# Two graph mean-aggregation layers, then edge-aware attention, with normalisation

A Trainium2 kernel in raw Bass, and a series of changes to it. Each change is traced through the code, then its result is given.

Edges are handled in groups of 640, five per partition, in rings of five turns. In the two aggregation passes the Pool engine gathers source rows by indirect DMA into numbered slots, the Vector engine builds one-hot matrices from `dst_ids`, the Tensor engine multiplies the two into PSUM, and the Vector engine adds the sums to node rows block by block. In the same loops edge-attribute tiles are transposed and multiplied by We on the Tensor engine, copied out and stored by the Scalar engine, and read back for the attention pass. The sync engine loads indices, destinations and attributes. Explicit semaphores order the engines, several of them starting with credits that the Vector engine's `engine_nop` instructions supply.

## The inputs

The reference program's inputs, by name, type and shape:

~~~text
x: float32 [12500, 64]
src: int32 [400000]
dst: int32 [400000]
edge_attr_64: float32 [400000, 64]
L0_gnn_W1_l: float32 [64, 64]
L0_gnn_b1_l: float32 [64]
L0_gnn_W1_r: float32 [64, 64]
L0_gnn_W2_l: float32 [64, 64]
L0_gnn_b2_l: float32 [64]
L0_gnn_W2_r: float32 [64, 64]
L1_gnn_Wq: float32 [64, 64]
L1_gnn_bq: float32 [64]
L1_gnn_Wk: float32 [64, 64]
L1_gnn_bk: float32 [64]
L1_gnn_We: float32 [64, 64]
L1_gnn_be: float32 [64]
L1_gnn_Wv: float32 [64, 64]
L1_gnn_bv: float32 [64]
~~~

## The kernel

This version passes the check below. Parts that the changes do not touch are left out, as marked.

~~~python
from contextlib import ExitStack
import numpy as np
import concourse.bass as bass
from concourse import mybir
F32 = mybir.dt.float32
BF16 = mybir.dt.bfloat16
F16 = mybir.dt.float16
I32 = mybir.dt.int32
ALU = mybir.AluOpType
ACT = mybir.ActivationFunctionType
AX = mybir.AxisListType.X
ENG = mybir.EngineType
P = 128
D = 64
HEADS = 4
HD = D // HEADS
K = 5
SLOTS = 5
SPLIT = 3
ROW = SPLIT * D
PAIRS = -(-K // 2)
CH = 7
SUBS = 5
EE_A, EE_B = 3, 2
AHEAD = 2
SUM_SLOTS = SLOTS - 1
BEHIND = 2
FREE = SLOTS - 1
W = 10
NUMBERS = 4
PARTS = ((0, 3), (3, 5))
EPS = 1e-5
def program(nc, x, edges, dst, W1l, b1, W1r, W2l, b2, W2r, Wq, bq, Wk, bk, We, be, Wv, bv, edge_attr, out):
    N = x.shape[0]
    E = dst.shape[0]
    NB = -(-N // P)
    FULL = N // P
    REST = N - FULL * P
    GE = P * K
    G = E // GE
    TURNS = G // SLOTS
    BIG = TURNS // SUBS
    RING = SUBS * SLOTS
    CHUNKS = NB // CH
    WIDE = TURNS // 15 * 15
    ZEROED = NB // (BIG - 1)
    GC = TURNS
    GS = G - GC
    SUM_RING = SUBS * SUM_SLOTS
    ROWS = SUBS * W
    HALF = NB // 2
# ... lines 52 to 55 left out
    h_rows = nc.dram_tensor("h_rows", (NB * P, D), F32, kind="Internal").ap()
    kv_rows = nc.dram_tensor("kv_rows", (NB * P, 2 * D), F32, kind="Internal").ap()
    ee_rows = nc.dram_tensor("ee_rows", (G, P, K * D), F32, kind="Internal").ap()
    be_dram = nc.dram_tensor("be_dram", (SPLIT, D), BF16, kind="Internal").ap()
    span_dram = nc.dram_tensor("span_dram", (4, TURNS, SLOTS), I32, kind="Internal").ap()
    with ExitStack() as ctx:
        def sb(name, shape, dt):
            return ctx.enter_context(nc.sbuf_tensor(name, shape, dt))
        def psum(name, shape, dt=F32):
            return ctx.enter_context(nc.psum_tensor(name, shape, dt))
        def sem(name):
            return ctx.enter_context(nc.semaphore(name))
# ... lines 68 to 100 left out
        def as_hots(tile, first):
            return tile[:, first:first + K * P].rearrange("p (k n) -> p k n", k=K)
# ... lines 103 to 155 left out
        we2 = sb("we2", [P, 2 * D], F32)
        be_parts = sb("be_parts", [P, 2 * PAIRS, D], BF16)
        be_row = sb("be_row", [1, 2, D], F32)
        be_split = sb("be_split", [1, SPLIT, D], BF16)
        ones16 = sb("ones16", [P, P], BF16)
        unused = sb("unused", [P, 1], F32)
        zero = sb("zero", [P, 1], F32)
        zeros16 = sb("zeros16", [P, K * D], BF16)
        bias = sb("bias", [P, 2, D], F32)
        span = sb("span", [TURNS, 5, SLOTS], I32)
        dst_all = node_h[0:TURNS].rearrange("p b f -> p (b f)").bitcast(I32)[:, 0:SLOTS * GE].rearrange(
            "p (r e) -> p r e", r=SLOTS)
        later = node_h[0:1].rearrange("p b f -> p (b f)")
# ... lines 169 to 210 left out
        HALVES = ((0, 4), (4, CH))
        kvq_parts = [(0, 2, ps_kv[:, 0:512]), (2, 2, ps_kv[:, 512:1024]), (4, 2, ps_e[:]), (6, 1, ps_hot32[:])]
        assert sum(count for _, count, _ in kvq_parts) == CH
        def halves_of(banks):
            return [(first, end, bank[:, 0:(end - first) * P]) for (first, end), bank in zip(HALVES, banks)]
# ... lines 216 to 223 left out
        def two_use(kind, c, half):
            at = two_order.index((kind, c, half))
            first, end = HALVES[half]
            return at, two_banks[at % 3][:, 0:(end - first) * P]
# ... lines 228 to 246 left out
        def hold(engine):
            engine.nop(nofuse=True)
# ... lines 249 to 301 left out
        def counted_words(engine, turn, n):
            _, words = nc.values_load_multi_w_load_instructions(
                counted_table[0:1, bass.ds(turn, n)],
                engines=[engine], min_val=0, max_val=2**31 - 1,
                skip_runtime_bounds_check_because="any word is one of the table's, which are not negative")
            return [((w >> 15) & 127, (w >> 8) & 127, (w >> 1) & 127, w & 1) for w in words]
        def sum_words(engine, turn, ahead, n):
            _, words = nc.values_load_multi_w_load_instructions(
                sum_table[0:1, bass.ds(turn * SUM_SLOTS + (BEHIND + 1 - ahead), n)],
                engines=[engine], min_val=0, max_val=2**31 - 1,
                skip_runtime_bounds_check_because="any word is one of the table's, which are not negative")
            return [(w & 65535, (w >> 16) & 127, w >> 23) for w in words]
# ... lines 314 to 318 left out
            return [(w & 65535, (w >> 16) & 127, w >> 23) for w in words]
        tiles_at = {}
        for s in range(SUBS):
            for k in range(K):
                tiles_at.setdefault(3 * s + (1 if k < 2 else 2), []).append((s, k))
        copied_at = {3 * s + 4: s for s in range(SUBS)}
        beyond_at = {3 * s + SLOTS: s for s in range(SUBS)}
        first_rows = 3 * SUBS + 1
        spread = SUM_RING - 1 - first_rows
        blocks_at = {first_rows + i: (i * NB // spread, (i + 1) * NB // spread) for i in range(spread)}
        def block_at(b):
            return nc.s_assert_within(
                b, 0, NB - 1, skip_runtime_bounds_check_because="blocks come from destinations below N, by the table")
        def over_features(a):
            return a.rearrange("p (i o) -> p i o", o=1).to_broadcast([P, CH, D])
        @block.sync
        def _(sp):
            first_sources = PARTS[0][1] * SUM_SLOTS
            sp.dma_start(src_ids[:, 0:first_sources, :], edges_v[:, GC:GC + first_sources, 0:K]).then_inc(ids_in, 16)
            dst_v = dst.rearrange("(q r e) -> q r e", q=TURNS, r=SLOTS)
            for first, end in ((0, WIDE), (WIDE, TURNS)):
                sp.dma_start(dst_all[first:end], dst_v[first:end]).then_inc(dst_landed, 16)
            for i, w in enumerate((W1l, W1r, W2l, W2r, Wk, Wv, Wq, We, We)):
                sp.dma_start(w_in[:, i, :], w).then_inc(w_landed, 16)
            for i, b in enumerate((bk, bv, bq)):
                sp.dma_start(wkvq[D:D + 1, i * D:(i + 1) * D], b.rearrange("(o d) -> o d", o=1)).then_inc(w_landed, 16)
            sp.dma_start(be_row[:, 0, :], be.rearrange("(o d) -> o d", o=1)).then_inc(w_landed, 16)
            for i, b in enumerate((b1, b2)):
                sp.dma_start(bias[:, i, :], b.rearrange("(o d) -> o d", o=1).to_broadcast([P, D])).then_inc(w_landed, 16)
            def store_rows(d, view, tile, parts):
                with sp.Fori(0, CHUNKS) as c:
                    sp.wait_ge(d.ready, c * parts + parts)
                    sp.dma_start(view[:, bass.ds(c * CH, CH), :], tile[:, bass.ds(c * CH, CH), :]).then_inc(d.stored, 16)
            def load_sources(part, ring, landed, slots, first_group):
                sp.wait_ge(ids_in, 16 * landed)
                first, end = PARTS[part]
                sp.dma_start(src_ids[:, first * slots:end * slots, :],
                             edges_v[:, bass.ds(ring * (SUBS * slots) + (first_group + first * slots), (end - first) * slots), 0:K]).then_inc(ids_in, 16)
            def load_destinations(first, count):
                sp.dma_start(dst_ids[:, bass.ds(first * K, count * K)].rearrange("p (g k) -> p g k", g=count),
                             edges_v[:, bass.ds(first, count), K:2 * K]).then_inc(dst_in, 16)
            def load_edges(ring):
                load_destinations(ring * SUM_RING + GC, SUM_RING)
                load_destinations(ring * SUBS, SUBS)
                sp.dma_start(counted_src[:, bass.ds(ring * (SUBS * K), SUBS * K)].rearrange("p (g k) -> p g k", g=SUBS),
                             edges_v[:, bass.ds(ring * SUBS, SUBS), 0:K]).then_inc(dst_in, 16)
            def load_attr(e, per):
                sp.dma_start(attr[:, 0:per, 0:K * D], attr_v[:, bass.ds(e, per), :]).then_inc(attr_in, 16)
            def feed_sums(p, phase, first_e, per):
                def refill(j, T, ring, rings, following, sources):
                    if following:
                        e = first_e + (T * SUBS + j + 1) * per
                        sp.wait_ge(ee_turned, e)
                        load_attr(e, per)
                    for part, (_, end) in enumerate(PARTS):
                        if j + 1 == end:
                            sp.wait_ge(p.summed, (T * SUBS + end) * SUM_SLOTS + FREE)
                            if sources:
                                load_sources(part, ring, 2 * (phase * BIG + rings) + part, SUM_SLOTS, GC)
                if phase:
                    sp.wait_ge(ee_turned, first_e)
                load_attr(first_e, per)
                with sp.Fori(0, BIG - 2) as T:
                    if not phase:
                        sp.wait_ge(dst_in, T * (16 * 3) + 16 * 6)
                        load_edges(T + 2)
                    for j in range(SUBS):
                        refill(j, T, T + 1, T + 1, True, True)
                if not phase:
                    sp.wait_ge(dst_in, 16 * 3 * BIG)
                    sp.dma_start(dst_ids[:, G * K:].rearrange("p (g k) -> p g k", g=AHEAD), edges_v[:, 0:AHEAD, K:2 * K]).then_inc(dst_in, 16)
                for T in (BIG - 2, BIG - 1):
                    for j in range(SUBS):
                        refill(j, T, (T + 1) % BIG, T + 1, T * SUBS + j + 1 < TURNS, not (phase and T == BIG - 1))
                if phase:
                    for part in range(len(PARTS)):
                        load_sources(part, 0, 2 * (2 * BIG) + part, SLOTS, 0)
            def feed_attention(p):
                sp.wait_ge(ee_stored, 16 * 2 * BIG * len(PARTS))
                def products(t):
                    for part, (first, end) in enumerate(PARTS):
                        sp.wait_ge(p.message, t * SLOTS + end)
                        sp.dma_start(ee_in[:, first:end].rearrange("p u k f -> p u (k f)"),
                                     ee_v[:, bass.ds(t * SLOTS + first, end - first), :]).then_inc(p.ee[part], 16)
                products(0)
                with sp.Fori(0, BIG - 1) as T:
                    for j in range(SUBS):
                        products(T * SUBS + j + 1)
                        for part, (_, end) in enumerate(PARTS):
                            if j + 1 == end:
                                load_sources(part, T + 1, 2 * (2 * BIG + T + 1) + part, SLOTS, 0)
                with sp.Fori(TURNS - SUBS + 1, TURNS) as t:
                    products(t)
            load_edges(0)
            sp.wait_ge(be_ready, 1)
            sp.dma_start(be_dram.rearrange("s d -> (s d)").rearrange("(o f) -> o f", o=1), be_split[:].rearrange("o s d -> o (s d)")).then_inc(be_stored, 16)
            sp.wait_ge(be_stored, 16)
            for i in range(2 * PAIRS):
                sp.dma_start(be_parts[0:SPLIT, i, :], be_dram).then_inc(be_landed, 16)
            load_sources(1, 0, 1, SUM_SLOTS, GC)
            sp.wait_ge(dst_in, 16 * 3)
            load_edges(1)
            feed_sums(sum_x, 0, 0, EE_A)
            store_rows(d_one, h_rows_v, node_h[:, :, D:2 * D], 1)
            feed_sums(sum_h, 1, EE_A * TURNS, EE_B)
            store_rows(d_kvq, kv_rows_v, node_h, len(kvq_parts))
            feed_attention(att)
            with sp.Fori(0, CHUNKS - 1) as c:
                sp.wait_ge(d_end.normed, c + 1)
                sp.dma_start(out_full[:, bass.ds(c * CH, CH), :], node_x[:, bass.ds(c * CH, CH), D:2 * D]).then_inc(d_end.stored, 16)
            sp.wait_ge(d_end.normed, CHUNKS)
            sp.dma_start(out_full[:, (CHUNKS - 1) * CH:FULL, :], node_x[:, (CHUNKS - 1) * CH:FULL, D:2 * D]).then_inc(d_end.stored, 16)
# ... lines 431 to 433 left out
        def _(pool):
            nc.gpsimd.memset(ident[:], 0.0).then_inc(idents, 1)
            pool.wait_ge(idents, 1)
            nc.gpsimd.affine_select(out=ident[:], in_=ident[:], compare_op=ALU.not_equal, fill=1.0, base=0,
                                    pattern=[[-1, P]], channel_multiplier=1).then_inc(idents, 1)
# ... lines 439 to 445 left out
                           allow_small_or_imprecise_dtypes=True).then_inc(idents, 1)
            def gather(p, through, phase, table_rows, into, width):
                def row_gather(into_slot, ids, got):
                    nc.gpsimd.indirect_dma_start(
                        out=into_slot, out_offset=None, in_=table_rows, in_offset=bass.IndirectOffsetOnAxis(ap=ids, axis=0),
                    ).then_inc(got, 16)
                def beyond_windows(T, j):
                    skipped, _, _, some = counted_words(ENG.Pool, T * SUBS + j, 1)[0]
                    with pool.If(some):
                        pool.wait_ge(p.number, T * NUMBERS + NUMBERS)
                        pool.wait_ge(p.o_added, skipped * NB + 1)
                        hold(pool)
                        for k in range(K):
                            row_gather(into[:, SLOTS, k, 0:width], ring_src[:, j * K + k:j * K + k + 1], p.o_got)
                def ring(T, first_slots_free, slots):
                    for j in range(SUBS):
                        for part, (first, _) in enumerate(PARTS):
                            if j == first:
                                pool.wait_ge(ids_in, T * (16 * len(PARTS)) + 16 * (phase * BIG * len(PARTS) + part + 1))
                        for u in range(slots):
                            at = j * slots + u
                            if not (first_slots_free and at < SLOTS):
                                pool.wait_ge(through, T * (SUBS * slots) + at + 1)
                                hold(pool)
                            if phase < 2 and at in beyond_at:
                                if first_slots_free and at == min(beyond_at):
                                    pool.wait_ge(table_ready, 1)
                                beyond_windows(T, beyond_at[at])
                            for k in range(K):
                                row_gather(into[:, at % SLOTS, k, 0:width], src_ids[:, at, k:k + 1], p.got[at % SLOTS])
                if phase == 2:
                    with pool.Fori(0, BIG) as T:
                        ring(T, False, SLOTS)
                elif phase:
                    with pool.Fori(0, BIG) as T:
                        ring(T, False, SUM_SLOTS)
# ... lines 482 to 485 left out
            def scale(c, d):
                pool.wait_ge(d.rooted, c + 1)
                z = node_x[:, c * CH:(c + 1) * CH, D:2 * D]
                nc.gpsimd.tensor_tensor(z, z, over_features(std[:, c * CH:(c + 1) * CH]), ALU.mult).then_inc(d.normed, 1)
            def split_queries(c):
                raw, rest = raw_queries[:, c % 2], raw_queries[:, 2]
                into = node_q[:, c * CH:(c + 1) * CH, :]
                pool.wait_ge(d_kvq.read, c + 1)
                nc.gpsimd.tensor_copy(into[:, :, 0:D], raw).then_inc(split_step, 1)
                pool.wait_ge(split_step, 3 * c + 1)
                nc.gpsimd.tensor_tensor(rest, raw, into[:, :, 0:D], ALU.subtract).then_inc(split_step, 1)
                pool.wait_ge(split_step, 3 * c + 2)
                nc.gpsimd.tensor_copy(into[:, :, D:2 * D], rest).then_inc(split_step, 1)
                pool.wait_ge(split_step, 3 * c + 3)
                nc.gpsimd.tensor_tensor(into[:, :, 2 * D:], rest, into[:, :, D:2 * D], ALU.subtract).then_inc(split_done, 1)
# ... lines 501 to 514 left out
        def _(pe):
# ... lines 516 to 526 left out
            def sum_group(to, one_hots, u, done):
                for k in range(K):
                    mm = nc.tensor.matmul(to[:, 0:D + 1], one_hots[:, k, :], sum_rows[:, u, k, :],
                                          start=(k == 0), stop=(k == K - 1))
                mm.then_inc(done, 1)
            def turn_attr(i, e, landed):
                pe.wait_ge(attr_in, landed)
                pe.wait_ge(ee_copied, e + 1)
                for pair in range(PAIRS):
                    tp = nc.tensor.transpose(ps_t[:, pair * P:(pair + 1) * P], attr[:, i, pair * P:(pair + 1) * P], ident[:])
                tp.then_inc(ee_turned, 1)
            def edge_products(e):
                pe.wait_ge(ee_copied, e + 2)
                nc.tensor.matmul(ps_e[:, 0:PAIRS * P], ones16[:], be_parts[:].rearrange("p i d -> p (i d)"), start=True, stop=False)
                for pair in range(PAIRS):
                    mm = nc.tensor.matmul(ps_e[:, pair * P:(pair + 1) * P], attrT[:, pair, :], we2[:],
                                          start=False, stop=(pair == PAIRS - 1))
                mm.then_inc(ee_made, 1)
            def sum_pairs(p, phase, first_e, per, nodes, width, rows_there, there):
# ... lines 546 to 564 left out
                def sum_windows(T):
                    pe.wait_ge(p.row_hot, T + 1)
                    for to, one_hots in zip(ps_windows, row_hots):
                        for s in range(SUBS):
                            mm = nc.tensor.matmul(to[:, s, 0:width], one_hots[0:ROWS, s, :], rows[0:ROWS, 0:width], start=True, stop=True)
                    mm.then_inc(p.row_summed, 1)
                def sum_beyond(T, s):
                    skipped, _, _, some = counted_words(ENG.PE, T * SUBS + s, 1)[0]
                    with pe.If(some):
                        pe.wait_ge(p.o_got, skipped * (16 * K) + 16 * K)
                        hold(pe)
                        with pe.Fori(0, NB) as b:
                            n = skipped * NB + b
                            pe.wait_ge(p.o_added, n + 1)
                            pe.wait_ge(p.o_hot, n + 1)
                            hold(pe)
                            sum_group(ps_further, sum_hot_x, SLOTS, p.o_summed)
                with pe.Fori(0, BIG) as T:
                    for j in range(SUBS):
                        t = T * SUBS + j
                        words = sum_words(ENG.PE, t, 0, SUM_SLOTS)
                        for u in range(SUM_SLOTS):
                            at = j * SUM_SLOTS + u
                            before, first, more = words[u]
                            g = t * SUM_SLOTS + u
                            pe.wait_ge(p.got[at % SLOTS], (T * (SUM_RING // SLOTS) + at // SLOTS) * (16 * K) + 16 * K)
                            pe.wait_ge(p.hot, g + (1 if at % 2 else 2))
                            hold(pe)
                            sum_group(ps_main[at % 4], sum_hot[at % 4], at % SLOTS, p.summed)
# ... lines 594 to 600 left out
                                    pe.wait_ge(p.x_added, n + 1)
                                    pe.wait_ge(p.x_hot, n + 1)
                                    hold(pe)
                                    sum_group(ps_further, sum_hot_x, at % SLOTS, p.x_summed)
                            if at in beyond_at:
                                sum_beyond(T, beyond_at[at])
                            e = first_e + t * per + u
                            if 0 < u <= per:
                                edge_products(e - 1)
                            if u < per:
                                turn_attr(u, e, t * 16 + 16 * (phase * TURNS + 1))
                    sum_windows(T)
            def turn_blocks(nodes, c, first, end, bank, done, columns_of=slice(None)):
                for i in range(first, end):
                    tp = nc.tensor.transpose(bank[:, (i - first) * P:(i - first + 1) * P], nodes[:, c * CH + i, columns_of], ident[:])
                tp.then_inc(done, 1)
            def layer_one(d):
                def turn(c):
                    pe.wait_ge(d.meant, c + 1)
                    for half, (first, end, bank) in enumerate(one_banks[c % 2]):
                        if c >= 2:
                            pe.wait_ge(d.copied, 2 * (c - 2) + half + 1)
                        turn_blocks(node_x, c, first, end, bank, d.turned)
                def multiply(c):
                    to = one_products[c % 2]
                    pe.wait_ge(d.copied, 2 * c + 2)
                    if c >= 2:
                        pe.wait_ge(d.read, c - 1)
                    for i in range(CH):
                        mm = nc.tensor.matmul(to[:, i * D:(i + 1) * D], turned_rows[c % 2][:, i, :], w1[:], start=True, stop=True)
                    mm.then_inc(d.product, 1)
                turn(0)
                for c in range(CHUNKS):
                    if c + 1 < CHUNKS:
                        turn(c + 1)
                    multiply(c)
# ... lines 637 to 744 left out
        def _(act):
# ... lines 746 to 753 left out
            def copy_turned(bank, into, first, end):
                return nc.scalar.copy(into[:, first:end, :], bank.rearrange("p (i j) -> p i j", i=end - first))
            def layer_one(d):
                for c in range(CHUNKS):
                    for half, (first, end, bank) in enumerate(one_banks[c % 2]):
                        act.wait_ge(d.turned, 2 * c + half + 1)
                        copy_turned(bank, turned_rows[c % 2], first, end).then_inc(d.copied, 1)
            def square(c, d, into):
                act.wait_ge(d.centred, c + 1)
                nc.scalar.activation(into, node_x[:, c * CH:(c + 1) * CH, D:2 * D], ACT.Square).then_inc(d.squared, 1)
            def root(c, d):
                act.wait_ge(d.var, c + 1)
                nc.scalar.activation(std[:, c * CH:(c + 1) * CH], var[:, c * CH:(c + 1) * CH], ACT.Sqrt).then_inc(d.std, 1)
# ... lines 767 to 793 left out
            def edge_tiles(p, first_e, per, parts_before):
                def copy_counts(T, s):
                    if s == 0:
                        act.wait_ge(p.rows, T + 1)
                    act.wait_ge(p.counted, T * (SUBS * K) + (s + 2) * K)
                    for half, bank in enumerate(ps_counts):
                        copied = nc.scalar.copy(counts[:, half * HALF:(half + 1) * HALF, s * W:(s + 1) * W], bank.rearrange("p (b r) -> p b r", b=HALF))
                    copied.then_inc(p.copied, 1)
                def copy_tile(e):
                    act.wait_ge(ee_turned, e + 1)
                    act.wait_ge(ee_made, e + 1)
                    nc.scalar.copy(attrT[:], ps_t[:, 0:PAIRS * P].rearrange("p (i j) -> p i j", i=PAIRS)).then_inc(ee_copied, 1)
                def copy_products(e, into):
                    act.wait_ge(ee_made, e + 2)
                    hold(act)
                    return nc.scalar.copy(into, ps_e[:, 0:K * D].rearrange("p (o f) -> p o f", o=1))
                with act.Fori(0, BIG) as T:
                    for part, (first, end) in enumerate(PARTS):
                        for j in range(first, end):
                            for u in range(SUM_SLOTS):
                                at = j * SUM_SLOTS + u
                                e = first_e + (T * SUBS + j) * per + u
                                if at in copied_at:
                                    copy_counts(T, copied_at[at])
                                if 0 < u <= per:
                                    i = (j - first) * per + u - 1
                                    out_tile = copy_products(e - 1, ee_out[part][:, i:i + 1, :])
                                if u < per:
                                    copy_tile(e)
                        out_tile.then_inc(ee_parts, 1)
                        parts = T * len(PARTS) + parts_before + part + 1
                        act.wait_ge(ee_parts, parts)
                        nc.scalar.dma_start(ee_v[:, bass.ds(first_e + T * (SUBS * per) + first * per, (end - first) * per), :],
                                            ee_out[part][:, 0:(end - first) * per, :]).then_inc(ee_stored, 16)
                        act.wait_ge(ee_stored, parts * 16)
            edge_tiles(sum_x, 0, EE_A, 0)
            layer_one(d_one)
            edge_tiles(sum_h, EE_A * TURNS, EE_B, BIG * len(PARTS))
            nc.scalar.activation(unused[:], zero[:], ACT.Sqrt)
            layer_two(d_two, d_kvq)
            act.wait_ge(split_done, CHUNKS)
            p, x = att, extra
            def copy_hots(g, u, first):
                act.wait_ge(p.query, g)
                hold(act)
                nc.scalar.copy(q_block[:].rearrange("p (a f) -> p a f", a=1), node_q[:, bass.ds(block_at(first), 1), :])
                act.wait_ge(p.hot_t, g + 1)
                nc.scalar.copy(hotT, ps_hot[:, 0:K * P].rearrange("p (i j) -> p i j", i=K)).then_inc(p.hot_c, 1)
            def widen(u):
                nc.scalar.copy(hot32[:, u], hot[:, u])
            def extra_copies(word):
                before, first, more = word
                with act.If(more):
                    with act.Fori(0, more) as j:
                        n = before + j
                        act.wait_ge(x.query, n + 1)
                        hold(act)
                        nc.scalar.copy(q_block_x.rearrange("p (a f) -> p a f", a=1),
# ... lines 852 to 859 left out
            with act.Fori(0, TURNS) as t:
                words = group_words(ENG.Activation, t, 0, SLOTS + 1)
                for u in range(SLOTS):
                    g = t * SLOTS + u
                    following = (u + 1) % SLOTS
                    copy_hots(g + 1, following, words[u + 1][1])
                    act.wait_ge(p.clipped, g + 1)
                    nc.scalar.activation(weight, clipped[:], ACT.Exp).then_inc(p.weight, 1)
                    widen(following)
# ... lines 869 to 876 left out
        def _(dve):
            v = nc.vector
            class Steps:
                def __init__(self, s, base=0):
                    self.s, self.base, self.n = s, base, 0
                def link(self, ins):
                    ins.then_inc(self.s, 1)
                    self.n += 1
                    dve.wait_ge(self.s, self.base + self.n)
            st = Steps(setup)
            v.engine_nop().then_inc(att.scored, 1)
            for s in (ee_copied, ee_made, sum_x.x_added, sum_h.x_added):
                v.engine_nop().then_inc(s, 1)
            v.engine_nop().then_inc(extra.added, 1)
            v.engine_nop().then_inc(extra.query, 1)
            for p in (sum_x, sum_h):
                for _ in range(FREE):
                    v.engine_nop().then_inc(p.summed, 1)
                for _ in range(K):
                    v.engine_nop().then_inc(p.counted, 1)
                for one in (p.copied, p.rows, p.o_added):
                    v.engine_nop().then_inc(one, 1)
            for _ in range(SLOTS - 1):
                v.engine_nop().then_inc(att.message, 1)
            v.memset(node_x[:, FULL, :], 0.0).then_inc(consts, 1)
            v.memset(node_x[:, 0:FULL, 0:D], 0.0)
# ... lines 903 to 951 left out
            v.tensor_copy(window_row[:, 1, :], crow_i[:, 0, :])
            v.tensor_copy(window_row[:, 0, :], irow[:, 2, 0:GC]).then_inc(windows_ready, 1)
            st.link(v.tensor_copy(srow_s[:, 1, 0:GS], irow[:, 0, GC:G]))
            st.link(v.tensor_tensor_scan(srow_s[:, 2, 1:GS + 1], srow[:, 0, 0:GS], srow_s[:, 1, 0:GS], 0.0, ALU.mult, ALU.add))
# ... lines 956 to 961 left out
            v.tensor_scalar(crow[:, 3, 0:GC], crow[:, 2, 0:GC], 1.0, float(NB - 1), ALU.add, ALU.min)
            st.link(v.tensor_tensor_scan(crow[:, 1, 1:GC + 1], srow[:, 0, 0:GC], crow[:, 0, 0:GC], 0.0, ALU.mult, ALU.add))
            st.link(v.scalar_tensor_tensor(crow[:, 4, 0:GC], crow[:, 1, 0:GC], float(1 << 15), crow[:, 0, 0:GC], ALU.mult, ALU.add))
            st.link(v.scalar_tensor_tensor(crow[:, 5, 0:GC], crow[:, 3, 0:GC], float(1 << 8), crow[:, 4, 0:GC], ALU.mult, ALU.add))
            st.link(v.scalar_tensor_tensor(crow[:, 6, 0:GC], crow[:, 2, 0:GC], 2.0, crow[:, 5, 0:GC], ALU.mult, ALU.add))
            v.tensor_copy(counted_table[:, 0:GC], crow[:, 6, 0:GC])
            dve.wait_ge(windows_spread, 1)
            v.tensor_copy(window, ps_e[:, 0:2 * GC].rearrange("p (m g) -> p m g", m=2)).then_inc(table_ready, 1)
            dve.wait_ge(table_ready, 1)
            def attention_table():
                st.link(v.tensor_copy(srow[:, 1, 0:G], irow[:, 0, :]))
                st.link(v.tensor_tensor_scan(srow[:, 2, 1:G + 1], srow[:, 0, 0:G], srow[:, 1, 0:G], 0.0, ALU.mult, ALU.add))
                st.link(v.tensor_copy(before, srow[:, 2, :]))
                v.tensor_copy(table[:, G + 1:G + 2], before[:, G:G + 1])
                v.tensor_tensor(table[:, 1:G + 1], before[:, 0:G], irow[:, 1, :], ALU.bitwise_or)
            def one_hot(g, b, into, ready):
                v.scalar_tensor_tensor(into, dst_ids[:, bass.ds(g * K, K)].rearrange("p (k o) -> p k o", o=1).to_broadcast([P, K, P]),
                                       base[:, bass.ds(b, 1)], columns.rearrange("p (o n) -> p o n", o=1).to_broadcast([P, K, P]),
                                       ALU.subtract, ALU.is_equal).then_inc(ready, 1)
            def add_rows(b, sums, nodes, count_edges):
                if count_edges:
                    v.tensor_tensor(degree[:, bass.ds(b, 1)], degree[:, bass.ds(b, 1)], sums[:, D:D + 1], ALU.add)
                return v.tensor_tensor(nodes[:, bass.ds(b, 1), 0:D], nodes[:, bass.ds(b, 1), 0:D],
                                       sums[:, 0:D].rearrange("p (o f) -> p o f", o=1), ALU.add)
            def sum_one_hots(g, b, into, ready):
                v.scalar_tensor_tensor(into, dst_ids[:, bass.ds((g + GC) * K, K)].rearrange("p (k o) -> p k o", o=1).to_broadcast([P, K, P]),
                                       base[:, bass.ds(b, 1)], sum_columns.rearrange("p (o n) -> p o n", o=1).to_broadcast([P, K, P]),
                                       ALU.subtract, ALU.is_equal).then_inc(ready, 1)
# ... lines 990 to 1005 left out
            def pair_hots(p, T, s, k):
                dve.wait_ge(p.counted, T * (SUBS * K) + (s * K + k + 1))
                at = s * K + k
                v.tensor_scalar(place_hot[:, k, :], sum_columns, place[:, at:at + 1], None, ALU.is_equal)
                v.tensor_scalar(pair_hot[:, k, :], numbers, pair[:, at:at + 1], None, ALU.is_equal).then_inc(p.pair_hot, 1)
            def beyond_window(p, T, s, nodes, count_edges):
                skipped, _, _, some = counted_words(ENG.DVE, T * SUBS + s, 1)[0]
                with dve.If(some):
                    v.tensor_scalar(outside[:, 0, :], pair[:, s * K:(s + 1) * K], 4096.0, -1e6, ALU.is_lt, ALU.mult).then_inc(p.o_step, 1)
                    dve.wait_ge(p.o_step, skipped * 2 + 1)
                    v.tensor_tensor(outside[:, 1, :], outside[:, 0, :], dst_ids[:, bass.ds(T * (SUBS * K) + s * K, K)], ALU.add).then_inc(p.o_step, 1)
                    dve.wait_ge(p.o_step, skipped * 2 + 2)
                    hold(dve)
                    with dve.Fori(0, NB) as b:
                        n = skipped * NB + b
                        v.scalar_tensor_tensor(sum_hot_x, outside[:, 1, :].rearrange("p (k o) -> p k o", o=1).to_broadcast([P, K, P]),
                                               base[:, bass.ds(b, 1)], sum_columns.rearrange("p (o n) -> p o n", o=1).to_broadcast([P, K, P]),
                                               ALU.subtract, ALU.is_equal).then_inc(p.o_hot, 1)
                        dve.wait_ge(p.o_summed, n + 1)
                        add_rows(b, ps_further, nodes, count_edges).then_inc(p.o_added, 1)
                        dve.wait_ge(p.o_added, n + 2)
                        hold(dve)
            def add_windows(p, T, words, last_words, nodes, count_edges):
                width = D + 1 if count_edges else D
                dve.wait_ge(p.rows, T + 2)
                v.tensor_copy(rows[0:ROWS, 0:width], ps_rows[:, 0:width])
                for i, one_hots in enumerate(row_hots):
                    made = v.scalar_tensor_tensor(one_hots[0:ROWS], row_node[0:ROWS].rearrange("p (k o) -> p k o", o=1).to_broadcast([ROWS, SUBS, P]),
                                                  base[0:ROWS, i:i + 1], sum_columns[0:ROWS].rearrange("p (o n) -> p o n", o=1).to_broadcast([ROWS, SUBS, P]),
                                                  ALU.subtract, ALU.is_equal)
                made.then_inc(p.row_hot, 1)
                for g, word in zip(range(SUM_RING - BEHIND, SUM_RING), last_words):
                    dve.wait_ge(p.summed, T * SUM_RING + (g + FREE + 1))
                    hold(dve)
                    further(p, word, T * SUM_RING + g, nodes, count_edges)
                dve.wait_ge(p.row_summed, T + 1)
                s = Steps(p.step, T * (2 * SUBS))
                for sums, which in zip(ps_windows, (2, 1)):
                    for i in range(SUBS):
                        s.link(add_rows(block_at(words[i][which]), sums[:, i, :], nodes, count_edges))
                hold(dve)
            def further(p, word, g, nodes, count_edges):
                before, first, more = word
                with dve.If(more):
                    with dve.Fori(0, more) as j:
                        n = before + j
                        b = block_at(first + j + 1)
                        sum_one_hots(g, b, sum_hot_x, p.x_hot)
                        dve.wait_ge(p.x_summed, n + 1)
                        add_rows(b, ps_further, nodes, count_edges).then_inc(p.x_added, 1)
                        dve.wait_ge(p.x_added, n + 2)
                        hold(dve)
            def add_two(p, words, at, n, nodes, count_edges):
                add_rows(block_at(words[0][1]), ps_main[at % 4], nodes, count_edges).then_inc(p.added, 1)
                dve.wait_ge(p.added, n)
                return add_rows(block_at(words[1][1]), ps_main[at % 4 + 1], nodes, count_edges)
            def sum_ring(p, T, nodes, count_edges):
                ring_numbers(p, T)
                for j in range(SUBS):
                    t = T * SUBS + j
                    words = sum_words(ENG.DVE, t, BEHIND + 1, SUM_SLOTS + 2 * BEHIND + 1)
                    for u in range(SUM_SLOTS):
                        at = j * SUM_SLOTS + u
                        g = t * SUM_SLOTS + u
                        if at >= BEHIND:
                            dve.wait_ge(p.summed, g + (FREE + 1 - BEHIND))
                            hold(dve)
                            further(p, words[u + 1], g - BEHIND, nodes, count_edges)
                        if at - BEHIND in beyond_at:
                            beyond_window(p, T, beyond_at[at - BEHIND], nodes, count_edges)
                        if at % 2:
                            dve.wait_ge(p.hot, g + 1)
                            add_two(p, words[u:u + 2], at - 3, T * (SUM_RING // 2) + at // 2 + 1, nodes, count_edges)
                        sum_one_hots(g + BEHIND, block_at(words[u + 2 * BEHIND + 1][1]), sum_hot[(at + BEHIND) % 4], p.hot)
                        for s, k in tiles_at.get(at + 1, []):
                            pair_hots(p, T, s, k)
                add_windows(p, T, counted_words(ENG.DVE, T * SUBS, SUBS), words[SUM_SLOTS + 1:SUM_SLOTS + BEHIND + 1], nodes, count_edges)
            def sum_pairs(p, nodes, count_edges, destinations_follow):
                for sums in ps_main[2:]:
                    v.memset(sums, 0.0)
                for g, word in enumerate(sum_words(ENG.DVE, 0, 0, BEHIND)):
                    sum_one_hots(g, block_at(word[1]), sum_hot[g], p.hot)
                if destinations_follow:
                    attention_table()
                    with dve.Fori(0, BIG - 1) as T:
                        dve.wait_ge(dst_in, T * (16 * 3) + 16 * 6)
                        hold(dve)
                        v.tensor_copy(node_h[:, bass.ds(T * ZEROED, ZEROED), 0:D], zero[:].rearrange("p (b f) -> p b f", b=1).to_broadcast([P, ZEROED, D]))
                        sum_ring(p, T, nodes, count_edges)
                    v.memset(node_h[:, (BIG - 1) * ZEROED:NB, 0:D], 0.0)
                    dve.wait_ge(dst_in, 16 * 3 * BIG + 16)
                    sum_ring(p, BIG - 1, nodes, count_edges)
                else:
                    with dve.Fori(0, BIG) as T:
                        sum_ring(p, T, nodes, count_edges)
                words = sum_words(ENG.DVE, TURNS, BEHIND, BEHIND)
                dve.wait_ge(p.hot, GS + BEHIND)
                add_two(p, words, 2, GS // 2 + 1, nodes, count_edges).then_inc(p.added, 1)
                dve.wait_ge(p.added, GS // 2 + 2)
            def mean(c, d, nodes):
                sums = nodes[:, c * CH:(c + 1) * CH, 0:D]
                v.tensor_tensor(sums, sums, over_features(degree[:, c * CH:(c + 1) * CH]), ALU.mult).then_inc(d.meant, 1)
            def centre(c, d):
                z = node_x[:, c * CH:(c + 1) * CH, D:2 * D]
                v.tensor_reduce(total[:, c % 2], z, AX, ALU.add).then_inc(d.totalled, 1)
                dve.wait_ge(d.totalled, c + 1)
                v.scalar_tensor_tensor(z, over_features(total[:, c % 2]), -1.0 / D, z, ALU.mult, ALU.add).then_inc(d.centred, 1)
            def variance(c, d, squared):
                of = var[:, c * CH:(c + 1) * CH]
                dve.wait_ge(d.squared, c + 1)
                v.tensor_reduce(of, squared, AX, ALU.add).then_inc(d.spread, 1)
                dve.wait_ge(d.spread, c + 1)
                v.tensor_scalar(of, of, 1.0 / D, EPS, ALU.mult, ALU.add).then_inc(d.var, 1)
            def inverse_root(c, d):
                dve.wait_ge(d.std, c + 1)
                of = std[:, c * CH:(c + 1) * CH]
                v.reciprocal(of, of).then_inc(d.rooted, 1)
            def products_in(bank):
                return bank[:, 0:CH * D].rearrange("p (i f) -> p i f", i=CH)
# ... lines 1125 to 1247 left out
def kernel(**inputs):
    import concourse.bacc as bacc
    from concourse.bass_utils import run_bass_kernel_spmd as run
    E = inputs["src"].shape[0]
# ... lines 1252 to 1259 left out
    for n, a in arrays.items():
        a = np.ascontiguousarray(a)
        feeds[f"in_{n}"] = a
        args.append(nc.dram_tensor(f"in_{n}", a.shape, mybir.dt.from_np(a.dtype), kind="ExternalInput").ap())
    shape = tuple(np.asarray(inputs["x"]).shape)
    args.append(nc.dram_tensor("out_0", shape, F32, kind="ExternalOutput").ap())
# ... lines 1266 to 1269 left out
~~~

## The check

Each version is built for the chip and then run in the instruction-level simulator with its race detector on. The run must end, and the outputs must be finite and agree with the reference within bounds. A version can fail by a data race (a PSUM bank conflict among them), a semaphore race, a deadlock, NaN or inf, wrong values, a read of memory that it has not written, or a refusal by the build. The simulator fills memory that was never written with NaN and refuses most reads of bytes that still belong to an earlier tile.

## Change 1, to the kernel above

This one passes the check and is taken as given; some later changes start from it.

~~~diff
--- before.py
+++ after.py
@@ -345,6 +345,8 @@
             sp.dma_start(be_row[:, 0, :], be.rearrange("(o d) -> o d", o=1)).then_inc(w_landed, 16)
             for i, b in enumerate((b1, b2)):
                 sp.dma_start(bias[:, i, :], b.rearrange("(o d) -> o d", o=1).to_broadcast([P, D])).then_inc(w_landed, 16)
+            sp.wait_ge(be_ready, 1)
+            sp.dma_start(be_dram.rearrange("s d -> (s d)").rearrange("(o f) -> o f", o=1), be_split[:].rearrange("o s d -> o (s d)")).then_inc(be_stored, 16)
             def store_rows(d, view, tile, parts):
                 with sp.Fori(0, CHUNKS) as c:
                     sp.wait_ge(d.ready, c * parts + parts)
@@ -357,11 +359,11 @@
             def load_destinations(first, count):
                 sp.dma_start(dst_ids[:, bass.ds(first * K, count * K)].rearrange("p (g k) -> p g k", g=count),
                              edges_v[:, bass.ds(first, count), K:2 * K]).then_inc(dst_in, 16)
-            def load_edges(ring):
-                load_destinations(ring * SUM_RING + GC, SUM_RING)
-                load_destinations(ring * SUBS, SUBS)
-                sp.dma_start(counted_src[:, bass.ds(ring * (SUBS * K), SUBS * K)].rearrange("p (g k) -> p g k", g=SUBS),
-                             edges_v[:, bass.ds(ring * SUBS, SUBS), 0:K]).then_inc(dst_in, 16)
+            def load_edges(ring, rings):
+                load_destinations(ring * SUM_RING + GC, rings * SUM_RING)
+                load_destinations(ring * SUBS, rings * SUBS)
+                sp.dma_start(counted_src[:, bass.ds(ring * (SUBS * K), rings * SUBS * K)].rearrange("p (g k) -> p g k", g=rings * SUBS),
+                             edges_v[:, bass.ds(ring * SUBS, rings * SUBS), 0:K]).then_inc(dst_in, 16)
             def load_attr(e, per):
                 sp.dma_start(attr[:, 0:per, 0:K * D], attr_v[:, bass.ds(e, per), :]).then_inc(attr_in, 16)
             def feed_sums(p, phase, first_e, per):
@@ -380,12 +382,12 @@
                 load_attr(first_e, per)
                 with sp.Fori(0, BIG - 2) as T:
                     if not phase:
-                        sp.wait_ge(dst_in, T * (16 * 3) + 16 * 6)
-                        load_edges(T + 2)
+                        sp.wait_ge(dst_in, T * (16 * 3) + 16 * 3)
+                        load_edges(T + 2, 1)
                     for j in range(SUBS):
                         refill(j, T, T + 1, T + 1, True, True)
                 if not phase:
-                    sp.wait_ge(dst_in, 16 * 3 * BIG)
+                    sp.wait_ge(dst_in, 16 * 3 * (BIG - 1))
                     sp.dma_start(dst_ids[:, G * K:].rearrange("p (g k) -> p g k", g=AHEAD), edges_v[:, 0:AHEAD, K:2 * K]).then_inc(dst_in, 16)
                 for T in (BIG - 2, BIG - 1):
                     for j in range(SUBS):
@@ -409,15 +411,11 @@
                                 load_sources(part, T + 1, 2 * (2 * BIG + T + 1) + part, SLOTS, 0)
                 with sp.Fori(TURNS - SUBS + 1, TURNS) as t:
                     products(t)
-            load_edges(0)
-            sp.wait_ge(be_ready, 1)
-            sp.dma_start(be_dram.rearrange("s d -> (s d)").rearrange("(o f) -> o f", o=1), be_split[:].rearrange("o s d -> o (s d)")).then_inc(be_stored, 16)
             sp.wait_ge(be_stored, 16)
             for i in range(2 * PAIRS):
                 sp.dma_start(be_parts[0:SPLIT, i, :], be_dram).then_inc(be_landed, 16)
+            load_edges(0, 2)
             load_sources(1, 0, 1, SUM_SLOTS, GC)
-            sp.wait_ge(dst_in, 16 * 3)
-            load_edges(1)
             feed_sums(sum_x, 0, 0, EE_A)
             store_rows(d_one, h_rows_v, node_h[:, :, D:2 * D], 1)
             feed_sums(sum_h, 1, EE_A * TURNS, EE_B)
@@ -965,15 +963,14 @@
             st.link(v.scalar_tensor_tensor(crow[:, 5, 0:GC], crow[:, 3, 0:GC], float(1 << 8), crow[:, 4, 0:GC], ALU.mult, ALU.add))
             st.link(v.scalar_tensor_tensor(crow[:, 6, 0:GC], crow[:, 2, 0:GC], 2.0, crow[:, 5, 0:GC], ALU.mult, ALU.add))
             v.tensor_copy(counted_table[:, 0:GC], crow[:, 6, 0:GC])
+            st.link(v.tensor_copy(srow[:, 1, 0:G], irow[:, 0, :]))
+            st.link(v.tensor_tensor_scan(srow[:, 2, 1:G + 1], srow[:, 0, 0:G], srow[:, 1, 0:G], 0.0, ALU.mult, ALU.add))
+            st.link(v.tensor_copy(before, srow[:, 2, :]))
+            v.tensor_copy(table[:, G + 1:G + 2], before[:, G:G + 1])
+            v.tensor_tensor(table[:, 1:G + 1], before[:, 0:G], irow[:, 1, :], ALU.bitwise_or)
             dve.wait_ge(windows_spread, 1)
             v.tensor_copy(window, ps_e[:, 0:2 * GC].rearrange("p (m g) -> p m g", m=2)).then_inc(table_ready, 1)
             dve.wait_ge(table_ready, 1)
-            def attention_table():
-                st.link(v.tensor_copy(srow[:, 1, 0:G], irow[:, 0, :]))
-                st.link(v.tensor_tensor_scan(srow[:, 2, 1:G + 1], srow[:, 0, 0:G], srow[:, 1, 0:G], 0.0, ALU.mult, ALU.add))
-                st.link(v.tensor_copy(before, srow[:, 2, :]))
-                v.tensor_copy(table[:, G + 1:G + 2], before[:, G:G + 1])
-                v.tensor_tensor(table[:, 1:G + 1], before[:, 0:G], irow[:, 1, :], ALU.bitwise_or)
             def one_hot(g, b, into, ready):
                 v.scalar_tensor_tensor(into, dst_ids[:, bass.ds(g * K, K)].rearrange("p (k o) -> p k o", o=1).to_broadcast([P, K, P]),
                                        base[:, bass.ds(b, 1)], columns.rearrange("p (o n) -> p o n", o=1).to_broadcast([P, K, P]),
@@ -1086,14 +1083,13 @@
                 for g, word in enumerate(sum_words(ENG.DVE, 0, 0, BEHIND)):
                     sum_one_hots(g, block_at(word[1]), sum_hot[g], p.hot)
                 if destinations_follow:
-                    attention_table()
                     with dve.Fori(0, BIG - 1) as T:
-                        dve.wait_ge(dst_in, T * (16 * 3) + 16 * 6)
+                        dve.wait_ge(dst_in, T * (16 * 3) + 16 * 3)
                         hold(dve)
                         v.tensor_copy(node_h[:, bass.ds(T * ZEROED, ZEROED), 0:D], zero[:].rearrange("p (b f) -> p b f", b=1).to_broadcast([P, ZEROED, D]))
                         sum_ring(p, T, nodes, count_edges)
                     v.memset(node_h[:, (BIG - 1) * ZEROED:NB, 0:D], 0.0)
-                    dve.wait_ge(dst_in, 16 * 3 * BIG + 16)
+                    dve.wait_ge(dst_in, 16 * 3 * (BIG - 1) + 16)
                     sum_ring(p, BIG - 1, nodes, count_edges)
                 else:
                     with dve.Fori(0, BIG) as T:
~~~

## Change 2, on top of change 1

~~~diff
--- before.py
+++ after.py
@@ -454,7 +454,7 @@
                         pool.wait_ge(p.o_added, skipped * NB + 1)
                         hold(pool)
                         for k in range(K):
-                            row_gather(into[:, SLOTS, k, 0:width], ring_src[:, j * K + k:j * K + k + 1], p.o_got)
+                            row_gather(into[:, SUM_SLOTS, k, 0:width], ring_src[:, j * K + k:j * K + k + 1], p.o_got)
                 def ring(T, first_slots_free, slots):
                     for j in range(SUBS):
                         for part, (first, _) in enumerate(PARTS):
@@ -462,7 +462,7 @@
                                 pool.wait_ge(ids_in, T * (16 * len(PARTS)) + 16 * (phase * BIG * len(PARTS) + part + 1))
                         for u in range(slots):
                             at = j * slots + u
-                            if not (first_slots_free and at < SLOTS):
+                            if not (first_slots_free and j == 0):
                                 pool.wait_ge(through, T * (SUBS * slots) + at + 1)
                                 hold(pool)
                             if phase < 2 and at in beyond_at:
@@ -470,7 +470,7 @@
                                     pool.wait_ge(table_ready, 1)
                                 beyond_windows(T, beyond_at[at])
                             for k in range(K):
-                                row_gather(into[:, at % SLOTS, k, 0:width], src_ids[:, at, k:k + 1], p.got[at % SLOTS])
+                                row_gather(into[:, u, k, 0:width], src_ids[:, at, k:k + 1], p.got[u])
                 if phase == 2:
                     with pool.Fori(0, BIG) as T:
                         ring(T, False, SLOTS)
@@ -1068,14 +1068,14 @@
                             dve.wait_ge(p.summed, g + (FREE + 1 - BEHIND))
                             hold(dve)
                             further(p, words[u + 1], g - BEHIND, nodes, count_edges)
-                        if at - BEHIND in beyond_at:
-                            beyond_window(p, T, beyond_at[at - BEHIND], nodes, count_edges)
                         if at % 2:
                             dve.wait_ge(p.hot, g + 1)
                             add_two(p, words[u:u + 2], at - 3, T * (SUM_RING // 2) + at // 2 + 1, nodes, count_edges)
                         sum_one_hots(g + BEHIND, block_at(words[u + 2 * BEHIND + 1][1]), sum_hot[(at + BEHIND) % 4], p.hot)
                         for s, k in tiles_at.get(at + 1, []):
                             pair_hots(p, T, s, k)
+                        if at in beyond_at:
+                            beyond_window(p, T, beyond_at[at], nodes, count_edges)
                 add_windows(p, T, counted_words(ENG.DVE, T * SUBS, SUBS), words[SUM_SLOTS + 1:SUM_SLOTS + BEHIND + 1], nodes, count_edges)
             def sum_pairs(p, nodes, count_edges, destinations_follow):
                 for sums in ps_main[2:]:
~~~

The change makes gather use slot u and p.got[u], sends the beyond-window rows to slot SUM_SLOTS, and calls beyond_window for group at at the end of iteration at. Two things are to be checked: whether sum_group reads the slot that row_gather filled and waits on its semaphore, and whether beyond_window and further run on the Vector engine in an order that the Tensor engine's sum_beyond can meet.

Groups 0 to 3 of ring 0 are gathered into slot u on `p.got[u]`, and `sum_group` reads `at % SLOTS`, the same slot. A slot is read twice: by the main product that increments `p.summed`, then by `sum_group(ps_further, sum_hot_x, at % SLOTS, p.x_summed)` for each further block.

The gather for at = 5 waits `through` at 6; with the FREE = 4 credits of `p.summed` that is two main products, groups 0 and 1. In the version it starts from, it fills slot 0, whose reads all precede group 1's product. Now it fills slot 1. Group 1's further product follows the very increment that frees the gather, and has waited only for `p.got[1]` at 80. Read and write of slot 1 are unordered, a race.

Group 4 also waits for `p.got[4]`, which no main gather raises, and `sum_beyond` reads slot SLOTS, not SUM_SLOTS. At the second place, a group with both further blocks and `some` would close a circle, but the earliest is group 5. Group 1 precedes all of these.

Verdict: it fails with a data race.

Result: the version failed with a data race.

~~~text
RaceCondition: Single-core race (core 0)
READ(kv) without proper synchronization with prior op WRITE(kv) that updates sx_got1 to 96, but this READ only waited on sx_got1 >= 80. The prior op is SDMA packets on SWDGE queue 0 (qPoolDynamic) engines 0,1,2,3,4,5,6,7,8,9,10,11,12,13,14,15 (#25 on engine 0).
Prior Instruction I-778 :  PL DMACopy out=[dt.float32@kv_set+325:[[3200, 128], [1, 64]]] in=[dt.float32@in_x_set:[[64, 12500], [1, 64]], dt.int32@src_ids_set+25:[[125, 128], [1, 1]], R[Pool_last_index_775]] queue=qPoolDynamic mode=Copy oob_is_err=True cce_op=AluOpType.bypass single_packet=False ant_dge_precooked=False  update:S[sx_got1]+=16
[cut]
~~~

## Change 3, to the kernel above

~~~diff
--- before.py
+++ after.py
@@ -159,6 +159,7 @@
         be_split = sb("be_split", [1, SPLIT, D], BF16)
         ones16 = sb("ones16", [P, P], BF16)
         unused = sb("unused", [P, 1], F32)
+        pause = sb("pause", [P, 128], F32)
         zero = sb("zero", [P, 1], F32)
         zeros16 = sb("zeros16", [P, K * D], BF16)
         bias = sb("bias", [P, 2, D], F32)
@@ -322,6 +323,8 @@
             for k in range(K):
                 tiles_at.setdefault(3 * s + (1 if k < 2 else 2), []).append((s, k))
         copied_at = {3 * s + 4: s for s in range(SUBS)}
+        turned_at = {EE_A: (0, 1, 2), EE_B: (0, 2)}
+        made_at = {EE_A: (1, 2, 3), EE_B: (2, 3)}
         beyond_at = {3 * s + SLOTS: s for s in range(SUBS)}
         first_rows = 3 * SUBS + 1
         spread = SUM_RING - 1 - first_rows
@@ -394,7 +397,7 @@
                     for part in range(len(PARTS)):
                         load_sources(part, 0, 2 * (2 * BIG) + part, SLOTS, 0)
             def feed_attention(p):
-                sp.wait_ge(ee_stored, 16 * 2 * BIG * len(PARTS))
+                sp.wait_ge(ee_stored, 16 * 2 * BIG * len(PARTS) + 16)
                 def products(t):
                     for part, (first, end) in enumerate(PARTS):
                         sp.wait_ge(p.message, t * SLOTS + end)
@@ -449,6 +452,9 @@
                     nc.gpsimd.indirect_dma_start(
                         out=into_slot, out_offset=None, in_=table_rows, in_offset=bass.IndirectOffsetOnAxis(ap=ids, axis=0),
                     ).then_inc(got, 16)
+                def paced_gather(*what):
+                    pool.drain()
+                    row_gather(*what)
                 def beyond_windows(T, j):
                     skipped, _, _, some = counted_words(ENG.Pool, T * SUBS + j, 1)[0]
                     with pool.If(some):
@@ -472,7 +478,7 @@
                                     pool.wait_ge(table_ready, 1)
                                 beyond_windows(T, beyond_at[at])
                             for k in range(K):
-                                row_gather(into[:, at % SLOTS, k, 0:width], src_ids[:, at, k:k + 1], p.got[at % SLOTS])
+                                paced_gather(into[:, at % SLOTS, k, 0:width], src_ids[:, at, k:k + 1], p.got[at % SLOTS])
                 if phase == 2:
                     with pool.Fori(0, BIG) as T:
                         ring(T, False, SLOTS)
@@ -604,11 +610,11 @@
                                     sum_group(ps_further, sum_hot_x, at % SLOTS, p.x_summed)
                             if at in beyond_at:
                                 sum_beyond(T, beyond_at[at])
-                            e = first_e + t * per + u
-                            if 0 < u <= per:
-                                edge_products(e - 1)
-                            if u < per:
-                                turn_attr(u, e, t * 16 + 16 * (phase * TURNS + 1))
+                            if u in made_at[per]:
+                                edge_products(t * per + (first_e + made_at[per].index(u)))
+                            if u in turned_at[per]:
+                                i = turned_at[per].index(u)
+                                turn_attr(i, t * per + (first_e + i), t * 16 + 16 * (phase * TURNS + 1))
                     sum_windows(T)
             def turn_blocks(nodes, c, first, end, bank, done, columns_of=slice(None)):
                 for i in range(first, end):
@@ -812,20 +818,21 @@
                         for j in range(first, end):
                             for u in range(SUM_SLOTS):
                                 at = j * SUM_SLOTS + u
-                                e = first_e + (T * SUBS + j) * per + u
+                                e = T * (SUBS * per) + (first_e + j * per)
                                 if at in copied_at:
                                     copy_counts(T, copied_at[at])
-                                if 0 < u <= per:
-                                    i = (j - first) * per + u - 1
-                                    out_tile = copy_products(e - 1, ee_out[part][:, i:i + 1, :])
-                                if u < per:
-                                    copy_tile(e)
+                                if u in made_at[per]:
+                                    made = made_at[per].index(u)
+                                    i = (j - first) * per + made
+                                    out_tile = copy_products(e + made, ee_out[part][:, i:i + 1, :])
+                                if u in turned_at[per]:
+                                    copy_tile(e + turned_at[per].index(u))
                         out_tile.then_inc(ee_parts, 1)
-                        parts = T * len(PARTS) + parts_before + part + 1
+                        parts = T * len(PARTS) + (parts_before + part + 1)
                         act.wait_ge(ee_parts, parts)
-                        nc.scalar.dma_start(ee_v[:, bass.ds(first_e + T * (SUBS * per) + first * per, (end - first) * per), :],
+                        act.wait_ge(ee_stored, parts * 16)
+                        nc.scalar.dma_start(ee_v[:, bass.ds(T * (SUBS * per) + (first_e + first * per), (end - first) * per), :],
                                             ee_out[part][:, 0:(end - first) * per, :]).then_inc(ee_stored, 16)
-                        act.wait_ge(ee_stored, parts * 16)
             edge_tiles(sum_x, 0, EE_A, 0)
             layer_one(d_one)
             edge_tiles(sum_h, EE_A * TURNS, EE_B, BIG * len(PARTS))
@@ -885,6 +892,7 @@
                     dve.wait_ge(self.s, self.base + self.n)
             st = Steps(setup)
             v.engine_nop().then_inc(att.scored, 1)
+            v.engine_nop().then_inc(ee_stored, 16)
             for s in (ee_copied, ee_made, sum_x.x_added, sum_h.x_added):
                 v.engine_nop().then_inc(s, 1)
             v.engine_nop().then_inc(extra.added, 1)
~~~

The change drains the Pool engine before each main gather, respaces the edge-tile steps by turned_at and made_at, and moves the ee_stored wait ahead of each store with a starting credit of 16. Two things are to be checked: whether an ee_out part is rewritten only after its previous store has landed, and whether ee_turned, ee_copied and ee_made keep matching counts under the new spacing.

Stores of `ee_out` are numbered by `parts` from 1, and the Vector engine's credit puts 16 on `ee_stored`. `act.wait_ge(ee_stored, parts * 16)` therefore passes when every store before number `parts` has landed, and one store is in flight at most. After store n of part 0, part 1 is filled; then comes the wait for 16(n + 1), which includes store n; only then is part 0 filled again. Part 1 follows one store later. `feed_attention` waits for the credit too.

With per = 3 the steps stay where they were. With per = 2, tiles are turned at u = 0 and 2 and products made at u = 2 and 3. On both engines the products of tile e still come before tile e + 1. The number is still first_e + t·per + index, so `edge_products(e + 1)`, waiting for `ee_copied` at e + 3, follows `copy_tile(e + 1)` and hence `copy_products(e)`, which empties `ps_e`. The counts match.

`pool.drain()` adds no dependency on another engine.

Verdict: it passes the check.

Result: the version passed the check.

## Change 4, on top of change 3

~~~diff
--- before.py
+++ after.py
@@ -453,7 +453,7 @@
                         out=into_slot, out_offset=None, in_=table_rows, in_offset=bass.IndirectOffsetOnAxis(ap=ids, axis=0),
                     ).then_inc(got, 16)
                 def paced_gather(*what):
-                    pool.drain()
+                    nc.gpsimd.memset(pause[:], 0.0)
                     row_gather(*what)
                 def beyond_windows(T, j):
                     skipped, _, _, some = counted_words(ENG.Pool, T * SUBS + j, 1)[0]
~~~

The change replaces the pool.drain() in paced_gather with a Pool memset of pause before each gather. Two things are to be checked: whether the successive memsets of pause, which carry no semaphore, are ordered against one another, and whether the waits on through and ids_in alone order each row_gather after the last reads of its slot and the landing of its indices.

`paced_gather` issues `nc.gpsimd.memset(pause[:], 0.0)`, which carries no `then_inc`, and then `row_gather`. For the first group k runs from 0 to 4, so five memsets write the same bytes. Between the first and the second stands one gather, whose increment goes to `p.got[0]` when its transfer completes, and the Pool engine does not wait for it. The `ids_in` wait precedes k = 0, and the `through` wait is left out while `at < SLOTS`. Nothing orders the second write of `pause` after the first: a race at the second gather.

On the chip the bytes would survive. The Trainium skill, "GPSIMD Engine Reference", states that each core serves its own 16 partitions of every instruction and starts the next after its share, so one core writes both zeros in turn. Only the check's rule is broken.

At the second place, `through` at `at + 1`, less four credits, means that group at − 4 has its main product, which follows every read of group at − 5 in that slot. `ids_in` is awaited per part. Both hold, but neither orders `pause`.

Verdict: it fails with a data race.

Result: the version failed with a data race.

~~~text
RaceCondition: Single-core race (core 0)
WRITE(pause) without proper synchronization with prior op WRITE(pause) which is Pool instruction #12, but this WRITE is only synchronized with Pool instructions through #5.
Prior Instruction I-665 :  PL Memset wait:S[ids_in]>=16 out=[dt.float32@pause_set:[[128, 128], [1, 128]]] mode=Const constant=0 
Current Instruction I-669 :  PL Memset out=[dt.float32@pause_set:[[128, 128], [1, 128]]] mode=Const constant=0 
~~~

## Change 5, on top of change 3

~~~diff
--- before.py
+++ after.py
@@ -159,7 +159,6 @@
         be_split = sb("be_split", [1, SPLIT, D], BF16)
         ones16 = sb("ones16", [P, P], BF16)
         unused = sb("unused", [P, 1], F32)
-        pause = sb("pause", [P, 128], F32)
         zero = sb("zero", [P, 1], F32)
         zeros16 = sb("zeros16", [P, K * D], BF16)
         bias = sb("bias", [P, 2, D], F32)
@@ -452,9 +451,6 @@
                     nc.gpsimd.indirect_dma_start(
                         out=into_slot, out_offset=None, in_=table_rows, in_offset=bass.IndirectOffsetOnAxis(ap=ids, axis=0),
                     ).then_inc(got, 16)
-                def paced_gather(*what):
-                    pool.drain()
-                    row_gather(*what)
                 def beyond_windows(T, j):
                     skipped, _, _, some = counted_words(ENG.Pool, T * SUBS + j, 1)[0]
                     with pool.If(some):
@@ -478,7 +474,7 @@
                                     pool.wait_ge(table_ready, 1)
                                 beyond_windows(T, beyond_at[at])
                             for k in range(K):
-                                paced_gather(into[:, at % SLOTS, k, 0:width], src_ids[:, at, k:k + 1], p.got[at % SLOTS])
+                                row_gather(into[:, at % SLOTS, k, 0:width], src_ids[:, at, k:k + 1], p.got[at % SLOTS])
                 if phase == 2:
                     with pool.Fori(0, BIG) as T:
                         ring(T, False, SLOTS)
~~~

The change deletes pause and paced_gather and has the main gathers call row_gather directly, without a drain. Two things are to be checked: whether the waits on through and ids_in order each gather after the last reads of its slot and the landing of src_ids, and whether no remaining line names pause or paced_gather.

The gather of group at fills slot `at % SLOTS`, last used by group at − 5. In the sum phases it waits `through` at 20T + at + 1; `p.summed` starts with FREE = 4 credits, so the main product of group at − 4 is done. The Tensor engine issues the main and further products of group at − 5 before it, and the Trainium skill, "TensorE: Matmul & The Clock Gate", states that matmuls complete in program order. In the first pass the first five groups of ring 0 find unused slots; the later passes keep the waits that they have in the kernel above, where no drain stands.

For the indices, `load_sources` waits for `16 * landed` before it issues, so one load is in flight, and the Pool engine's `ids_in` wait at the start of each part means that part has landed. The removed drain did not wait for matmuls or for the index loads of `load_sources`, so it ordered neither.

`pause` was named by its `sb` line, and `paced_gather` by its definition and one call; the three hunks remove all of them. `row_gather(into_slot, ids, got)` stays defined and takes the same three arguments, as `beyond_windows` already passes them.

Verdict: it passes the check.

Result: the version passed the check.

## Change 6, on top of change 1

This one passes the check and is taken as given; later changes start from it.

~~~diff
--- before.py
+++ after.py
@@ -1068,14 +1068,14 @@
                             dve.wait_ge(p.summed, g + (FREE + 1 - BEHIND))
                             hold(dve)
                             further(p, words[u + 1], g - BEHIND, nodes, count_edges)
-                        if at - BEHIND in beyond_at:
-                            beyond_window(p, T, beyond_at[at - BEHIND], nodes, count_edges)
                         if at % 2:
                             dve.wait_ge(p.hot, g + 1)
                             add_two(p, words[u:u + 2], at - 3, T * (SUM_RING // 2) + at // 2 + 1, nodes, count_edges)
                         sum_one_hots(g + BEHIND, block_at(words[u + 2 * BEHIND + 1][1]), sum_hot[(at + BEHIND) % 4], p.hot)
                         for s, k in tiles_at.get(at + 1, []):
                             pair_hots(p, T, s, k)
+                        if at in beyond_at:
+                            beyond_window(p, T, beyond_at[at], nodes, count_edges)
                 add_windows(p, T, counted_words(ENG.DVE, T * SUBS, SUBS), words[SUM_SLOTS + 1:SUM_SLOTS + BEHIND + 1], nodes, count_edges)
             def sum_pairs(p, nodes, count_edges, destinations_follow):
                 for sums in ps_main[2:]:
~~~

## Change 7, on top of change 6

~~~diff
--- before.py
+++ after.py
@@ -1064,10 +1064,9 @@
                     for u in range(SUM_SLOTS):
                         at = j * SUM_SLOTS + u
                         g = t * SUM_SLOTS + u
-                        if at >= BEHIND:
-                            dve.wait_ge(p.summed, g + (FREE + 1 - BEHIND))
-                            hold(dve)
-                            further(p, words[u + 1], g - BEHIND, nodes, count_edges)
+                        dve.wait_ge(p.summed, g + (FREE + 1 - BEHIND))
+                        hold(dve)
+                        further(p, words[u + 1], g - BEHIND, nodes, count_edges)
                         if at % 2:
                             dve.wait_ge(p.hot, g + 1)
                             add_two(p, words[u:u + 2], at - 3, T * (SUM_RING // 2) + at // 2 + 1, nodes, count_edges)
~~~

The change drops the condition at >= BEHIND, so the p.summed wait and further run in every iteration of sum_ring, the first two of each ring included. Two things are to be checked: whether the sum_table words ahead of group 0 have more equal to zero, and whether each group's further blocks are added exactly once between sum_ring and add_windows.

`sum_words(ENG.DVE, t, BEHIND + 1, ...)` starts three columns ahead of the turn's own words, so in ring 0 the iterations at = 0 and 1 take the words of groups −2 and −1. Their content does not decide the matter; ring 1 does.

There at = 0 has g = 20 and runs `further(p, words[1], 18)`, and at = 1 runs group 19. `add_windows` at the end of ring 0 already ran both, through `range(SUM_RING - BEHIND, SUM_RING)`. The same overlap returns in every later ring. Where such a word has `more` = 1 and n = `before`, the second pass increments `p.x_hot` again, finds `p.x_summed` at n + 1 already, adds `ps_further` a second time and increments `p.x_added`.

The next further block is n + 1. The Tensor engine waits for n + 2 on both semaphores; `p.x_added`, with its credit, holds that in any case, and the extra count supplies it on `p.x_hot`, so it reads `sum_hot_x` before that block's one-hot exists. The Vector engine then writes `sum_hot_x` after waiting only for `p.summed`, the main product that precedes this read. Read and write are unordered.

Verdict: it fails with a data race.

Result: the version failed with a data race.

~~~text
RaceCondition: Single-core race (core 0)
WRITE(kv) without proper synchronization with prior op READ(kv) which is PE instruction #2348, but this WRITE is only synchronized with PE instructions through #2343.
Prior Instruction I-3637 :  PE Matmult out=[dt.float32@ps_hot32_set:[[512, 128], [1, 65]]] in=[dt.float32@kv_set+650:[[3200, 128], [1, 65]], dt.float32@kv_set+1950:[[3200, 128], [1, 128]]] start_tensor_calc=True stop_tensor_calc=False tile_size=(128, 128) tile_position=(0, 0) 
[cut]
~~~

## Change 8, on top of change 6

~~~diff
--- before.py
+++ after.py
@@ -1064,12 +1064,10 @@
                     for u in range(SUM_SLOTS):
                         at = j * SUM_SLOTS + u
                         g = t * SUM_SLOTS + u
-                        if at >= BEHIND:
-                            dve.wait_ge(p.summed, g + (FREE + 1 - BEHIND))
-                            hold(dve)
-                            further(p, words[u + 1], g - BEHIND, nodes, count_edges)
+                        dve.wait_ge(p.summed, g + (FREE + 1 - BEHIND))
+                        hold(dve)
+                        further(p, words[u + 1], g - BEHIND, nodes, count_edges)
                         if at % 2:
-                            dve.wait_ge(p.hot, g + 1)
                             add_two(p, words[u:u + 2], at - 3, T * (SUM_RING // 2) + at // 2 + 1, nodes, count_edges)
                         sum_one_hots(g + BEHIND, block_at(words[u + 2 * BEHIND + 1][1]), sum_hot[(at + BEHIND) % 4], p.hot)
                         for s, k in tiles_at.get(at + 1, []):
~~~

The change runs the p.summed wait and further in every iteration of sum_ring and removes the p.hot wait in front of add_two. Two things are to be checked: whether each group's further blocks are added once between sum_ring and add_windows, and whether the second add_rows of one add_two has completed before the next add_two reads the same nodes and degree columns.

In ring 1, at = 0 and 1 run `further` for groups 18 and 19, which `add_windows` of ring 0 has run already. Blocks of a word with `more` are added twice. That fault needs ring 1; the second place is met in ring 0.

In `add_two` the first `add_rows` is awaited on `p.added`; the second increments nothing. At at = 7 the removed wait was `p.hot` at 8: two early one-hots plus iterations 0 to 5, and iteration 5's follows its `add_two`. What remains is `p.summed` at 10, groups 0 to 5, where group 5 waited for `p.hot` at 6, iteration 3. `pair_hots` waits `p.counted` at 12, five credits and seven tiles built by iteration 3. `further` and `beyond_window` wait only under their conditions.

When groups 3 and 4 share a block (or, two pairs earlier at at = 3, the word ahead of group 0 names group 0's block), one `degree` column is read with its last write unordered. The Trainium skill, "VectorE: DVE Perf Modes", says one op in between removes such staleness, and several stand here, so for this pair only the check's rule is broken.

Verdict: it fails with a data race.

Result: the version failed with a data race.

~~~text
RaceCondition: Single-core race (core 0)
READ(degree) without proper synchronization with prior op WRITE(degree) which is DVE instruction #156, but this READ is only synchronized with DVE instructions through #155.
Prior Instruction I-9528 : DVE TensorTensor out=[dt.float32@degree_set:R[DVE_tmp_9535][[98, 128], [1, 1]]] in=[dt.float32@degree_set:R[DVE_tmp_9535][[98, 128], [1, 1]], dt.float32@ps_q_set+129:[[512, 128], [1, 1]]] op=AluOpType.add 
Current Instruction I-9768 : DVE TensorTensor out=[dt.float32@degree_set:R[DVE_tmp_9776][[98, 128], [1, 1]]] in=[dt.float32@degree_set:R[DVE_tmp_9776][[98, 128], [1, 1]], dt.float32@ps_sum_set+64:[[512, 128], [1, 1]]] op=AluOpType.add 
~~~
